# A change to a kernel

A Trainium2 kernel in Tile for eight cores. Each change is traced through the code before it is run; then its result is given, and at the end why.

## The inputs

From the reference program:

~~~python
kernel_name = 'mk_prb_d1_jaxref_r4_476f96'
~~~

The reference program's inputs, by name, type and shape, before any split over the cores:

~~~text
L0_attn_u: bfloat16 [1, 2048, 512]
L0_attn_in_proj_w: bfloat16 [2320, 512]
L0_attn_conv_w: bfloat16 [1280, 4]
L0_attn_conv_b: bfloat16 [1280]
L0_attn_dt_bias: bfloat16 [16]
L0_attn_A_log: bfloat16 [16]
L0_attn_D_skip: bfloat16 [16]
L0_attn_norm_w: bfloat16 [1024]
L0_attn_out_proj_w: bfloat16 [512, 1024]
L0_ffn_w_gate_router: bfloat16 [8, 512]
L0_ffn_w_gate_proj: bfloat16 [8, 192, 512]
L0_ffn_w_up_proj: bfloat16 [8, 192, 512]
L0_ffn_w_down_proj: bfloat16 [8, 512, 192]
~~~

## The kernel

This version passes the check below.

~~~python
import ml_dtypes
import numpy as np
from concourse import bass, mybir
from concourse.libnrt import (
    PhysicalAddress,
    get_dma_mask_from_physical,
    logical_to_physical_core_id,
)
bf16 = mybir.dt.bfloat16
f32 = mybir.dt.float32
u32 = mybir.dt.uint32
ET = mybir.EngineType
AF = mybir.ActivationFunctionType
OP = mybir.AluOpType
GROUPS = [list(range(8))]
PSUM = bass.MemoryType.PSUM
def input_shard_spec():
    return {}
def phys_of(arm, r):
    lg = arm.logical - arm.logical % 8 + r
    return logical_to_physical_core_id(lg, arm.node_id_4, trn_type="TRN2")
def consts():
    i = np.arange(128)
    cb = np.zeros((128, 648), np.float32)
    cb[:, 0:128] = np.eye(128)
    cb[:, 128:256] = 1.0 / 512
    cb[:, 256:384] = i[:, None] <= i[None, :]
    cb[:, 384:512] = 1.0
    cb[:, 512:640] = i[:, None] > i[None, :]
    cb[:, 640:648] = np.arange(8)
    flag = np.ones((8, 128), np.float32)
    flag[0] = 0.0
    return cb.astype(ml_dtypes.bfloat16), flag
def kernel(tc, ins, outs):
    nc = tc.nc
    V, S, G, T, SP = nc.vector, nc.scalar, nc.gpsimd, nc.tensor, nc.sync
    x = ins["L0_attn_u"][0]
    win = ins["L0_attn_in_proj_w"]
    out = outs[0][0]
    cbn, flagn = consts()
    cb_d = nc.inline_tensor(cbn, name="cb_d")
    flag_d = nc.inline_tensor(flagn, name="flag_d")
    with (
        tc.sbuf_pool(name="sb", bufs=1) as sb,
        tc.sbuf_pool(name="wk", bufs=3) as wk,
        tc.tile_pool(name="dram", bufs=1, space=bass.MemoryType.DRAM) as dr,
        tc.tile_pool(name="ps", bufs=4, space=PSUM) as ps,
        tc.tile_pool(name="pst", bufs=2, space=PSUM) as pst,
        tc.tile_pool(name="acc", bufs=2, space=PSUM) as accp,
        tc.manual_schedule(engines={ET.Activation, ET.DVE, ET.Pool, ET.PE, ET.SP}),
    ):
        S.preload_act_table_set("natural_log_exp_and_others")
        pid = SP.partition_id()
        cb = sb.tile([128, 648], bf16, name="cb")
        G.dma_start(out=cb[:], in_=cb_d[:])
        ident, o512, tri, ones, upp = (cb[:, i * 128 : i * 128 + 128] for i in range(5))
        iota8 = cb[:, 640:648]
        xT = sb.tile([128, 4, 272], bf16, name="xT")
        SP.dma_start_transpose(out=xT[:, :, 16:272], in_=x[bass.ds(pid * 256, 256), :])
        apid = S.partition_id()
        hx = sb.tile([12, 128], bf16, name="hx")
        S.dma_start(out=hx[:], in_=x[bass.ds(((apid + 7) % 8) * 256 + 253, 3), :].rearrange("t (k p) -> (t k) p", p=128))
        flag = sb.tile([128, 1], f32, name="flag")
        S.dma_start(out=flag[:], in_=flag_d[bass.ds(apid, 1), :].rearrange("a p -> p a"))
        rows = sb.tile([10, 768], bf16, name="rows")
        G.dma_start(out=rows[:, 0:512], in_=ins["L0_attn_conv_w"].rearrange("(m p) k -> m (p k)", p=128))
        G.dma_start(out=rows[:, 512:640], in_=ins["L0_attn_conv_b"].rearrange("(m p) -> m p", p=128))
        G.dma_start(out=rows[0:8, 640:768], in_=ins["L0_attn_norm_w"].rearrange("(m p) -> m p", p=128))
        bcl = sb.tile([128, 3, 16], bf16, name="bcl")
        for i, n in enumerate(["L0_attn_dt_bias", "L0_attn_A_log", "L0_attn_D_skip"]):
            G.dma_start(out=bcl[:, i, :], in_=ins[n][None, :].to_broadcast([128, 16]))
        wr = sb.tile([8, 512], bf16, name="wr")
        G.dma_start(out=wr[:], in_=ins["L0_ffn_w_gate_router"][:])
        def wT(name, src, r0, r1):
            t = sb.tile([128, 4, r1 - r0], bf16, name=name)
            SP.dma_start_transpose(out=t[:], in_=src[r0:r1, :])
            return t
        W1 = wT("W1", win, 2048, 2320)
        WX = [wT(f"WX{i}", win, 1024 + 512 * i, 1536 + 512 * i) for i in range(2)]
        WZ = wT("WZ", win, 0, 1024)
        xres = sb.tile([128, 2, 512], bf16, name="xres")
        wg_f = ins["L0_ffn_w_gate_proj"].rearrange("e f d -> (e f) d")
        wu_f = ins["L0_ffn_w_up_proj"].rearrange("e f d -> (e f) d")
        WG, WU = [], []
        for i in range(2):
            WG.append(wT(f"WG{i}", wg_f, 768 * i, 768 * i + 768))
            WU.append(wT(f"WU{i}", wu_f, 768 * i, 768 * i + 768))
        wd_f = ins["L0_ffn_w_down_proj"].rearrange("e d f -> (e d) f")
        WDA = sb.tile([128, 8, 512], bf16, name="WDA")
        SP.dma_start_transpose(out=WDA[:].rearrange("p e d -> p (e d)")[:, None, :], in_=wd_f[:, 0:128])
        WDB = sb.tile([128, 8, 512], bf16, name="WDB")
        SP.dma_start_transpose(out=WDB[:].rearrange("p e d -> p (e d)")[:, None, :], in_=wd_f[:, 64:192])
        WO = sb.tile([128, 8, 512], bf16, name="WO")
        SP.dma_start(out=xres[:], in_=x[bass.ds(pid * 256, 256), :].rearrange("(t p) d -> p t d", p=128))
        def pe_warm(n):
            for i in range(n):
                T.matmul(wps[:], lhsT=warm[:, 0:128], rhs=warm[:], start=True, stop=True)
        warm = sb.tile([128, 512], bf16, name="warm")
        V.memset(warm[:], 0.0)
        epsc = sb.tile([128, 1], f32, name="epsc")
        V.memset(epsc[:], 1e-5)
        mhalf = sb.tile([128, 1], f32, name="mhalf")
        V.memset(mhalf[:], -0.5)
        wps = accp.tile([128, 512], f32, tag="acc", name="wps")
        pe_warm(7)
        cwp = pst.tile([128, 40], bf16, tag="t", name="cwp")
        for k in range(4):
            T.transpose(cwp[:, k * 10 : k * 10 + 10], rows[:, k:512:4], ident[0:10, 0:10])
        pe_warm(1)
        cwf = sb.tile([128, 40], f32, name="cwf")
        V.tensor_copy(out=cwf[:], in_=cwp[:])
        dg = sb.tile([128, 10, 4, 128], bf16, name="dg")
        def mkdg(m, eng):
            for k in range(4):
                c = cwf[:, k * 10 + m : k * 10 + m + 1]
                if eng is S:
                    S.activation(out=dg[:, m, k, :], in_=ident, func=AF.Copy, scale=c)
                else:
                    eng.tensor_scalar(out=dg[:, m, k, :], in0=ident, scalar1=c, scalar2=1.0, op0=OP.mult, op1=OP.mult)
        hxp = pst.tile([128, 12], bf16, tag="t", name="hxp")
        T.transpose(hxp[:], hx[:], ident[0:12, 0:12])
        V.tensor_scalar(out=xT[:, :, 13:16], in0=hxp[:].rearrange("p (t k) -> p k t", t=3), scalar1=flag[:, 0:1], scalar2=None, op0=OP.mult)
        pe_warm(1)
        mean_ps = ps.tile([128, 512], f32, tag="mm", name="mean_ps")
        for k in range(4):
            T.matmul(mean_ps[:, 0:259], lhsT=o512, rhs=xT[:, k, 13:272], start=k == 0, stop=k == 3)
        mkdg(7, S)
        for m in (8, 9, 0, 1):
            mkdg(m, G)
        pe_warm(3)
        xc = sb.tile([128, 4, 259], bf16, name="xc")
        sq = sb.tile([128, 4, 259], bf16, name="sq")
        for k in range(4):
            V.tensor_tensor(out=xc[:, k, :], in0=xT[:, k, 13:272], in1=mean_ps[:, 0:259], op=OP.subtract)
            S.activation(out=sq[:, k, :], in_=xc[:, k, :], func=AF.Square)
        var_ps = ps.tile([128, 512], f32, tag="mm", name="var_ps")
        for k in range(4):
            T.matmul(var_ps[:, 0:259], lhsT=o512, rhs=sq[:, k, :], start=k == 0, stop=k == 3)
        vt_ps = pst.tile([128, 512], f32, tag="t", name="vt_ps")
        for tt in range(2):
            for k in range(4):
                T.matmul(vt_ps[:, tt : tt + 1], lhsT=sq[:, k, 3 + tt * 128 : 131 + tt * 128], rhs=o512[:, 0:1], start=k == 0, stop=k == 3)
        dps = pst.tile([128, 512], f32, tag="t", name="dps")
        for tt in range(2):
            for k in range(4):
                T.matmul(dps[:, tt * 16 : tt * 16 + 16], lhsT=xc[:, k, 3 + tt * 128 : 131 + tt * 128], rhs=W1[:, k, 256:272], start=k == 0, stop=k == 3)
        rstd = sb.tile([128, 259], f32, name="rstd")
        rtok = sb.tile([128, 2], f32, name="rtok")
        S.activation(out=rtok[:], in_=vt_ps[:, 0:2], func=AF.Ln, bias=epsc[:, 0:1])
        S.activation(out=rtok[:], in_=rtok[:], func=AF.Exp, scale=-0.5)
        S.activation(out=rstd[:], in_=var_ps[:, 0:259], func=AF.Ln, bias=epsc[:, 0:1])
        S.activation(out=rstd[:], in_=rstd[:], func=AF.Exp, scale=-0.5)
        xn = sb.tile([128, 4, 256], bf16, name="xn")
        for m in (5, 6):
            mkdg(m, V)
        raw = sb.tile([128, 10, 259], bf16, name="raw")
        def inproj(m):
            w, c = (W1, (m - 8) * 128) if m >= 8 else (WX[m // 4], (m % 4) * 128)
            p = accp.tile([128, 512], f32, tag="acc", name="ipp")
            for k in range(4):
                T.matmul(p[:, 0:259], lhsT=w[:, k, c : c + 128], rhs=xc[:, k, :], start=k == 0, stop=k == 3)
            return p
        def evac(m, p):
            V.tensor_tensor(out=raw[:, m, :], in0=p[:, 0:259], in1=rstd[:], op=OP.mult)
        bcf = sb.tile([128, 2, 16], f32, name="bcf")
        V.tensor_copy(out=bcf[:], in_=bcl[:, 0:2, :])
        eA = sb.tile([128, 16], f32, name="eA")
        S.activation(out=eA[:], in_=bcf[:, 1, :], func=AF.Exp)
        dv = sb.tile([128, 8, 32], f32, name="dv")
        u_, a_, dt_, cs_, w2_, w2p, r2, dec_ = (dv[:, i, :] for i in range(8))
        def th(a):
            return a.rearrange("p (t h) -> p t h", t=2)
        for tt in range(2):
            V.scalar_tensor_tensor(out=u_[:, tt * 16 : tt * 16 + 16], in0=dps[:, tt * 16 : tt * 16 + 16], scalar=rtok[:, tt : tt + 1], in1=bcf[:, 0, :], op0=OP.mult, op1=OP.add)
        V.scalar_tensor_tensor(out=a_, in0=u_, scalar=-1.0, in1=u_, op0=OP.mult, op1=OP.max)
        S.activation(out=a_, in_=a_, func=AF.Exp, scale=-1.0)
        S.activation(out=a_, in_=a_, func=AF.Ln, bias=1.0)
        p8 = inproj(8)
        p9 = inproj(9)
        evac(8, p8)
        V.scalar_tensor_tensor(out=dt_, in0=u_, scalar=0.0, in1=a_, op0=OP.max, op1=OP.add)
        dA = sb.tile([128, 32], f32, name="dA")
        V.scalar_tensor_tensor(out=th(dA[:]), in0=th(dt_), scalar=-1.0, in1=eA[:].unsqueeze(1).to_broadcast([128, 2, 16]), op0=OP.mult, op1=OP.mult)
        dAb = sb.tile([128, 32], bf16, name="dAb")
        V.tensor_copy(out=dAb[:], in_=dA[:])
        E = [sb.tile([128, 16, 128], bf16, name=f"E{i}") for i in range(2)]
        def dus(tt, q):
            r = []
            for i in range(4):
                h = tt * 16 + 4 * q + i
                dU = wk.tile([128, 128], bf16, name="dU", bufs=8)
                if i % 2:
                    G.tensor_scalar(out=dU[:], in0=upp, scalar1=dA[:, h : h + 1], scalar2=1.0, op0=OP.mult, op1=OP.mult)
                else:
                    V.tensor_scalar(out=dU[:], in0=upp, scalar1=dA[:, h : h + 1], scalar2=None, op0=OP.mult)
                r.append(dU)
            return r
        def decay(tt, q, r):
            sps = ps.tile([128, 512], f32, tag="mm", name="sps")
            for i in range(4):
                T.matmul(sps[:, i * 128 : i * 128 + 128], lhsT=r[i][:], rhs=tri, start=True, stop=True)
            S.activation(out=E[tt][:, 4 * q : 4 * q + 4, :].rearrange("p h l -> p (h l)"), in_=sps[:], func=AF.Exp)
        mkdg(4, S)
        evac(9, p9)
        p = inproj(0)
        Dt = sb.tile([128, 2, 16], f32, name="Dt")
        eb = sb.tile([128, 32], bf16, name="eb")
        for n in range(8):
            r = dus(n // 4, n % 4)
            pn = inproj(n + 1) if n < 7 else None
            evac(n, p)
            p = pn
            decay(n // 4, n % 4, r)
            if n == 1:
                cps = pst.tile([128, 512], f32, tag="t", name="cps")
                T.matmul(cps[:, 0:32], lhsT=tri, rhs=dAb[:], start=True, stop=True)
                T.matmul(cps[:, 32:64], lhsT=ones, rhs=dAb[:], start=True, stop=True)
                V.tensor_copy(out=cs_, in_=cps[:, 0:32])
                V.tensor_tensor(out=r2, in0=cps[:, 32:64], in1=cs_, op=OP.subtract)
                S.activation(out=eb[:], in_=cps[:, 0:32], func=AF.Exp)
                S.activation(out=Dt[:].rearrange("p t h -> p (t h)"), in_=cps[:, 32:64], func=AF.Exp)
                S.activation(out=dec_, in_=r2, func=AF.Exp)
            if n == 5:
                nbp = pst.tile([128, 18], bf16, tag="t", name="nbp")
                T.transpose(nbp[:, 0:10], rows[:, 512:640], ident[0:10, 0:10])
                T.transpose(nbp[:, 10:18], rows[0:8, 640:768], ident[0:8, 0:8])
                nbf = sb.tile([128, 18], f32, name="nbf")
                V.tensor_copy(out=nbf[:], in_=nbp[:])
                cbf, nwf = nbf[:, 0:10], nbf[:, 10:18]
        for m in (2, 3):
            mkdg(m, G)
        for k in range(4):
            G.tensor_tensor(out=xn[:, k, :], in0=xc[:, k, 3:259], in1=rstd[:, 3:259], op=OP.mult)
        S.preload_act_table_set("silu_and_others")
        def conv(m, o):
            p = ps.tile([128, 512], f32, tag="mm", name="cvp")
            for k in range(4):
                T.matmul(p[:, 0:256], lhsT=dg[:, m, k, :], rhs=raw[:, m, k : k + 256], start=k == 0, stop=k == 3)
            S.activation(out=o, in_=p[:, 0:256], func=AF.Silu, bias=cbf[:, m : m + 1])
        BC = sb.tile([128, 2, 256], bf16, name="BC")
        xsT = sb.tile([128, 8, 256], bf16, name="xsT")
        xs = sb.tile([128, 2, 1024], bf16, name="xs")
        xde = sb.tile([128, 3, 1024], bf16, name="xde")
        zs = sb.tile([128, 8, 256], bf16, name="zs")
        def hb8(ap):
            return ap.unsqueeze(2).to_broadcast([128, 8, 64])
        def h8(ap):
            return ap.rearrange("p (h q) -> p h q", h=8)
        def xtok(half, tt):
            hsl = slice(half * 512, half * 512 + 512)
            tp = pst.tile([128, 512], bf16, tag="t", name="xtp")
            for i in range(4):
                T.transpose(tp[:, i * 128 : i * 128 + 128], xsT[:, half * 4 + i, tt * 128 : tt * 128 + 128], ident)
            w = slice(tt * 16 + half * 8, tt * 16 + half * 8 + 8)
            S.activation(out=xs[:, tt, hsl], in_=tp[:], func=AF.Copy)
            V.tensor_tensor(out=h8(xde[:, tt, hsl]), in0=h8(xs[:, tt, hsl]), in1=hb8(wb[:, w]), op=OP.mult)
        def xdt(tt):
            xv = xs[:, tt, :].rearrange("p (h q) -> p h q", h=16)
            G.tensor_tensor(out=xv, in0=xv, in1=wb[:, 32 + tt * 16 : 48 + tt * 16].unsqueeze(2).to_broadcast([128, 16, 64]), op=OP.mult)
        def zproj(mm):
            p = ps.tile([128, 512], f32, tag="mm", name="zp")
            for j in range(2):
                m = mm * 2 + j
                for k in range(4):
                    T.matmul(p[:, j * 256 : j * 256 + 256], lhsT=WZ[:, k, m * 128 : m * 128 + 128], rhs=xn[:, k, :], start=k == 0, stop=k == 3)
            S.activation(out=zs[:, 2 * mm : 2 * mm + 2, :].rearrange("p m l -> p (m l)"), in_=p[:], func=AF.Silu)
        for m in (8, 9):
            conv(m, BC[:, m - 8, :])
        V.tensor_tensor(out=w2_, in0=dt_, in1=dec_, op=OP.mult)
        V.tensor_tensor(out=w2p[:, 0:16], in0=w2_[:, 0:16], in1=Dt[:, 1, :], op=OP.mult)
        V.tensor_copy(out=w2p[:, 16:32], in_=w2_[:, 16:32])
        wb = sb.tile([128, 80], bf16, name="wb")
        V.tensor_copy(out=wb[:, 0:32], in_=w2p)
        V.tensor_copy(out=wb[:, 32:64], in_=dt_)
        V.tensor_copy(out=wb[:, 64:80], in_=dec_[:, 0:16])
        etp = pst.tile([16, 256], bf16, tag="t", name="etp")
        for tt in range(2):
            T.transpose(etp[:, tt * 128 : tt * 128 + 128], eb[:, tt * 16 : tt * 16 + 16], ident)
        eT = sb.tile([16, 256], bf16, name="eT")
        V.tensor_copy(out=eT[:], in_=etp[:])
        e_d = dr.tile([16, 256], bf16, name="e_d")
        G.dma_start(out=e_d[:], in_=eT[:])
        Ce = sb.tile([128, 16, 256], bf16, name="Ce")
        WrT = sb.tile([128, 4, 9], bf16, name="WrT")
        wrp = pst.tile([128, 4, 8], bf16, tag="t", name="wrp")
        for k in range(4):
            T.transpose(wrp[:, k, :], wr[:, k * 128 : k * 128 + 128], ident[0:8, 0:8])
        V.tensor_copy(out=WrT[:, :, 0:8], in_=wrp[:])
        V.memset(WrT[:, :, 8:9], 1.0 / 512)
        for m in (0, 1):
            conv(m, xsT[:, m, :])
        Btok = sb.tile([128, 2, 128], bf16, name="Btok")
        CBm = sb.tile([128, 2, 128], bf16, name="CBm")
        btp = pst.tile([128, 256], bf16, tag="t", name="btp")
        for tt in range(2):
            T.transpose(btp[:, tt * 128 : tt * 128 + 128], BC[:, 0, tt * 128 : tt * 128 + 128], ident)
        V.tensor_copy(out=Btok[:].rearrange("p t n -> p (t n)"), in_=btp[:])
        cbp = pst.tile([128, 512], f32, tag="t", name="cbp")
        for tt in range(2):
            c = slice(tt * 128, tt * 128 + 128)
            T.matmul(cbp[:, c], lhsT=BC[:, 0, c], rhs=BC[:, 1, c], start=True, stop=True)
        V.tensor_tensor(out=CBm[:], in0=cbp[:, 0:256].rearrange("p (t l) -> p t l", t=2), in1=tri.unsqueeze(1).to_broadcast([128, 2, 128]), op=OP.mult)
        G.tensor_tensor(out=E[1][:], in0=E[1][:], in1=CBm[:, 1:2, :].to_broadcast([128, 16, 128]), op=OP.mult)
        for m in (2, 3):
            conv(m, xsT[:, m, :])
        rps = pst.tile([128, 512], f32, tag="t", name="rps")
        for k in range(4):
            T.matmul(rps[:, 0:8], lhsT=o512, rhs=WrT[:, k, 0:8], start=k == 0, stop=k == 3)
        for tt in range(2):
            c0 = 8 + tt * 9
            for k in range(4):
                T.matmul(rps[:, c0 : c0 + 9], lhsT=xT[:, k, 16 + tt * 128 : 144 + tt * 128], rhs=WrT[:, k, :], start=k == 0, stop=k == 3)
        rs = sb.tile([128, 64], f32, name="rs")
        V.tensor_copy(out=rs[:, 0:26], in_=rps[:, 0:26])
        rr = rs[:, 8:26].rearrange("p (t c) -> p t c", t=2)
        rt = sb.tile([128, 2, 64], f32, name="rt")
        ix = sb.tile([128, 2, 8], u32, name="ix")
        V.tensor_scalar(out=rt[:, :, 40:41], in0=rr[:, :, 8:9], scalar1=-512.0, scalar2=None, op0=OP.mult)
        for tt in range(2):
            V.scalar_tensor_tensor(out=rt[:, tt, 0:8], in0=rs[:, 0:8], scalar=rt[:, tt, 40:41], in1=rr[:, tt, 0:8], op0=OP.mult, op1=OP.add)
        for tt in range(2):
            V.max(out=rt[:, tt, 8:16], in_=rt[:, tt, 0:8])
        for tt in range(2):
            V.max_index(out=ix[:, tt, :], in_max=rt[:, tt, 8:16], in_values=rt[:, tt, 0:8])
        V.tensor_tensor(out=rt[:, :, 42:43], in0=rt[:, :, 9:10], in1=rt[:, :, 8:9], op=OP.subtract)
        V.tensor_tensor(out=rt[:, :, 42:43], in0=rt[:, :, 42:43], in1=rtok[:].unsqueeze(2), op=OP.mult)
        V.tensor_copy(out=rt[:, :, 16:18], in_=ix[:, :, 0:2])
        conv(4, xsT[:, 4, :])
        S.activation(out=rt[:, :, 43:44], in_=rt[:, :, 42:43], func=AF.Tanh, scale=0.5)
        xtok(0, 0)
        conv(5, xsT[:, 5, :])
        xtok(0, 1)
        conv(6, xsT[:, 6, :])
        conv(7, xsT[:, 7, :])
        V.tensor_scalar(out=rt[:, :, 44:45], in0=rt[:, :, 43:44], scalar1=-0.5, scalar2=0.5, op0=OP.mult, op1=OP.add)
        V.tensor_scalar(out=rt[:, :, 45:46], in0=rt[:, :, 43:44], scalar1=0.5, scalar2=0.5, op0=OP.mult, op1=OP.add)
        for q in range(2):
            o = rt[:, :, 24 + 8 * q : 32 + 8 * q]
            V.tensor_tensor(out=o, in0=iota8.unsqueeze(1).to_broadcast([128, 2, 8]), in1=rt[:, :, 16 + q : 17 + q].to_broadcast([128, 2, 8]), op=OP.is_equal)
        for q in range(2):
            o = rt[:, :, 24 + 8 * q : 32 + 8 * q]
            V.tensor_tensor(out=o, in0=o, in1=rt[:, :, 44 + q : 45 + q].to_broadcast([128, 2, 8]), op=OP.mult)
        wbf = sb.tile([128, 2, 8], bf16, name="wbf")
        V.tensor_tensor(out=wbf[:], in0=rt[:, :, 24:32], in1=rt[:, :, 32:40], op=OP.add)
        Dcf = sb.tile([128, 8], f32, name="Dcf")
        for i in range(2):
            V.tensor_copy(out=Dcf[64 * i : 64 * i + 64, :], in_=bcl[64 * i : 64 * i + 64, 2, i:16:2])
        xDz = sb.tile([128, 8, 256], bf16, name="xDz")
        for m in range(8):
            G.tensor_scalar(out=xDz[:, m, :], in0=xsT[:, m, :], scalar1=Dcf[:, m : m + 1], scalar2=1.0, op0=OP.mult, op1=OP.mult)
        zproj(0)
        xtok(1, 0)
        zproj(1)
        xtok(1, 1)
        wtp = accp.tile([8, 256], bf16, tag="acc", name="wtp")
        for tt in range(2):
            T.transpose(wtp[:, tt * 128 : tt * 128 + 128], wbf[:, tt, :], ident)
        wTt = sb.tile([8, 256], bf16, name="wTt")
        w_d = dr.tile([8, 256], bf16, name="w_d")
        wbc = sb.tile([128, 8, 256], bf16, name="wbc")
        send = sb.tile([128, 8, 132], bf16, name="send")
        Dal = sb.tile([128, 8, 2], f32, name="Dal")
        V.tensor_tensor(out=Dal[:], in0=Dt[:, 0, :].rearrange("p (s f) -> p s f", s=8), in1=Dt[:, 1, :].rearrange("p (s f) -> p s f", s=8), op=OP.mult)
        V.tensor_copy(out=send[:, :, 128:130], in_=Dal[:])
        V.tensor_tensor(out=send[:, :, 130:132], in0=Dal[:], in1=send[:, :, 128:130], op=OP.subtract)
        def state(half):
            hsl = slice(half * 512, half * 512 + 512)
            p = ps.tile([128, 512], f32, tag="mm", name="sp_")
            for tt in range(2):
                T.matmul(p[:], lhsT=Btok[:, tt, :], rhs=xde[:, tt, hsl], start=tt == 0, stop=tt == 1)
            S.activation(out=send[:, half * 4 : half * 4 + 4, 0:128], in_=p[:].rearrange("p (s f) -> p s f", s=4), func=AF.Copy)
        xdt(0)
        xdt(1)
        state(0)
        zproj(2)
        state(1)
        rcv = sb.tile([128, 8, 132], bf16, name="rcv")
        with tc.collective(replica_groups=GROUPS, shared_outs=[rcv[:]], sems=1) as cc:
            inc = cc.remote_dma_broadcast_einops(rcv[:], send[:], remote_sem=cc.sems[0], rearrange="R P S F -> S P R F")
            cc.wait_inc(cc.sems[0], inc, acquire=[rcv[:]])
        V.tensor_copy(out=wTt[:], in_=wtp[:])
        G.dma_start(out=Ce[:], in_=e_d[:].unsqueeze(0).to_broadcast([128, 16, 256]))
        G.dma_start(out=w_d[:], in_=wTt[:])
        G.dma_start(out=wbc[:], in_=w_d[:].unsqueeze(0).to_broadcast([128, 8, 256]))
        zproj(3)
        V.tensor_tensor(out=E[0][:], in0=E[0][:], in1=CBm[:, 0:1, :].to_broadcast([128, 16, 128]), op=OP.mult)
        hT = sb.tile([128, 12, 256], bf16, name="hT")
        st0 = sb.tile([128, 1024], f32, name="st0")
        def gu_mm(j):
            i, c = j // 6, (j % 6) * 128
            p = ps.tile([128, 512], f32, tag="mm", name="gup")
            for k in range(4):
                T.matmul(p[:, 0:256], lhsT=WG[i][:, k, c : c + 128], rhs=xn[:, k, :], start=k == 0, stop=k == 3)
            for k in range(4):
                T.matmul(p[:, 256:512], lhsT=WU[i][:, k, c : c + 128], rhs=xn[:, k, :], start=k == 0, stop=k == 3)
            sg = wk.tile([128, 256], bf16, name="sg", bufs=5)
            S.activation(out=sg[:], in_=p[:, 0:256], func=AF.Silu)
            return p, sg
        def gu_up(j, p, sg):
            V.tensor_tensor(out=hT[:, j, :], in0=sg[:], in1=p[:, 256:512], op=OP.mult)
        def gu_w(j):
            e0 = 2 * (j // 3)
            for q in range(2) if j % 3 == 1 else (j % 3 // 2,):
                c = slice(64 * q, 64 * q + 64) if j % 3 == 1 else slice(0, 128)
                V.tensor_tensor(out=hT[c, j, :], in0=hT[c, j, :], in1=wbc[c, e0 + q, :], op=OP.mult)
        def st0mm():
            for half in range(2):
                hsl = slice(half * 512, half * 512 + 512)
                p = accp.tile([128, 512], f32, tag="acc", name="sp0")
                T.matmul(p[:], lhsT=Btok[:, 0, :], rhs=xde[:, 2, hsl], start=True, stop=True)
                S.activation(out=st0[:, hsl], in_=p[:], func=AF.Copy)
        pre = sb.tile([128, 8, 128], f32, name="pre")
        preb = sb.tile([128, 8, 128], bf16, name="preb")
        Df = sb.tile([128, 8, 2], f32, name="Df")
        prv0 = sb.tile([128, 8, 128], bf16, name="prv0")
        V.memset(preb[:, 0, :], 0.0)
        G.tensor_tensor(out=xde[:, 2, :].rearrange("p (h q) -> p h q", h=16), in0=xs[:, 0, :].rearrange("p (h q) -> p h q", h=16),
                        in1=wb[:, 64:80].unsqueeze(2).to_broadcast([128, 16, 64]), op=OP.mult)
        pend = [gu_mm(j) for j in range(3)]
        for j in range(3):
            gu_up(j, *pend[j])
        V.tensor_tensor(out=Df[:], in0=rcv[:, :, 128:130], in1=rcv[:, :, 130:132], op=OP.add)
        V.tensor_copy(out=pre[:, 1, :], in_=rcv[:, 0, 0:128])
        for r in range(2, 8):
            for j in range(2):
                c = slice(j * 64, j * 64 + 64)
                V.scalar_tensor_tensor(out=pre[:, r, c], in0=pre[:, r - 1, c], scalar=Df[:, r - 1, j : j + 1], in1=rcv[:, r - 1, c], op0=OP.mult, op1=OP.add)
        V.tensor_copy(out=preb[:, 1:8, :], in_=pre[:, 1:8, :])
        with tc.collective(replica_groups=GROUPS, shared_outs=[prv0[:]], sems=1) as cc:
            inc = cc.remote_dma_broadcast_einops(prv0[:], preb[:], remote_sem=cc.sems[0], rearrange="R P S F -> S P R F")
            cc.wait_inc(cc.sems[0], inc, acquire=[prv0[:]])
        SP.dma_start_transpose(out=WO[:], in_=ins["L0_attn_out_proj_w"][:])
        for m in range(8):
            G.tensor_tensor(out=xDz[:, m, :], in0=xDz[:, m, :], in1=zs[:, m, :], op=OP.mult)
        G.tensor_tensor(out=Ce[:, :, 128:256], in0=Ce[:, :, 128:256], in1=BC[:, 1:2, 128:256].to_broadcast([128, 16, 128]), op=OP.mult)
        WDM = sb.tile([128, 4, 512], bf16, name="WDM")
        for j in range(3, 12):
            p, sg = gu_mm(j)
            if j == 4:
                st0mm()
            gu_up(j, p, sg)
            if 4 <= j < 8:
                V.tensor_copy(out=WDM[0:64, j - 4, :], in_=WDB[64:128, 2 * (j - 4), :])
                V.tensor_copy(out=WDM[64:128, j - 4, :], in_=WDA[0:64, 2 * (j - 4) + 1, :])
            if j == 5:
                V.tensor_tensor(out=Ce[:, :, 0:128], in0=Ce[:, :, 0:128], in1=BC[:, 1:2, 0:128].to_broadcast([128, 16, 128]), op=OP.mult)
            if j >= 6:
                gu_w(2 * (j - 6))
                gu_w(2 * (j - 6) + 1)
        prv1 = sb.tile([128, 1024], bf16, name="prv1")
        p0 = prv0[:].rearrange("p s f -> p (s f)")
        tmp = pre[:].rearrange("p r f -> p (r f)")
        for m in range(0, 8, 2):
            S.activation(out=WO[:, m, :], in_=WO[:, m, :], func=AF.Copy, scale=nwf[:, m : m + 1])
            V.tensor_scalar(out=WO[:, m + 1, :], in0=WO[:, m + 1, :], scalar1=nwf[:, m + 1 : m + 2], scalar2=None, op0=OP.mult)
        mx = sb.tile([128, 2, 512], f32, name="mx")
        fo = sb.tile([128, 2, 512], bf16, name="fo")
        g = sb.tile([128, 2, 8, 512], bf16, name="g")
        out_v = out.rearrange("(r t p) d -> t p r d", p=128, t=2)
        ybs = [sb.tile([128, 8, 128], bf16, name=f"yb{tt}") for tt in range(2)]
        def down(tt):
            p = accp.tile([128, 512], f32, tag="acc", name="dn")
            for j in range(12):
                i = j // 3
                w = (WDA[:, 2 * i, :], WDM[:, i, :], WDB[:, 2 * i + 1, :])[j % 3]
                T.matmul(p[:], lhsT=hT[:, j, tt * 128 : tt * 128 + 128], rhs=w, start=j == 0, stop=j == 11)
            V.tensor_tensor(out=mx[:, tt, :], in0=p[:], in1=xres[:, tt, :], op=OP.add)
        def yout(tt):
            ts_ = slice(tt * 128, tt * 128 + 128)
            pv = p0 if tt == 0 else prv1[:]
            yb = ybs[tt]
            yq = xde[:, tt, :].rearrange("p (m l) -> p m l", m=8)
            for half in range(2):
                msl = slice(half * 4, half * 4 + 4)
                p = ps.tile([128, 512], f32, tag="mm", name="yp")
                for h in range(half * 8, half * 8 + 8):
                    o = p[64 * (h % 2) : 64 * (h % 2) + 64, (h // 2 % 4) * 128 : (h // 2 % 4) * 128 + 128]
                    T.matmul(o, lhsT=xs[:, tt, h * 64 : h * 64 + 64], rhs=E[tt][:, h, :], start=True, stop=False)
                    T.matmul(o, lhsT=pv[:, h * 64 : h * 64 + 64], rhs=Ce[:, h, ts_], start=False, stop=True)
                V.tensor_tensor(out=yb[:, msl, :], in0=p[:].rearrange("p (m l) -> p m l", m=4), in1=zs[:, msl, ts_], op=OP.mult)
                V.tensor_tensor(out=yb[:, msl, :], in0=yb[:, msl, :], in1=xDz[:, msl, ts_], op=OP.add)
                S.activation(out=yq[:, msl, :], in_=yb[:, msl, :], func=AF.Square)
        def rms(tt):
            yq = xde[:, tt, :].rearrange("p (m l) -> p m l", m=8)
            ss = pst.tile([128, 512], f32, tag="t", name="ss")
            for m in range(8):
                T.matmul(ss[:, 0:1], lhsT=yq[:, m, :], rhs=ones[:, 0:1], start=m == 0, stop=m == 7)
            ssq = wk.tile([128, 2], f32, name="ssq", bufs=2)
            V.tensor_scalar(out=ssq[:, 1:2], in0=ss[:, 0:1], scalar1=1.0 / 1024, scalar2=1e-5, op0=OP.mult, op1=OP.add)
            G.tensor_tensor(out=ssq[:, 0:1], in0=ssq[:, 1:2], in1=mhalf[:], op=OP.pow)
            return ssq
        def final(tt, d0, d1, ssq):
            yb = ybs[tt]
            p = accp.tile([128, 512], f32, tag="acc", name="op")
            for m in range(8):
                T.matmul(p[:, 0 : d1 - d0], lhsT=yb[:, m, :], rhs=WO[:, m, d0:d1], start=m == 0, stop=m == 7)
            V.scalar_tensor_tensor(out=fo[:, tt, d0:d1], in0=p[:, 0 : d1 - d0], scalar=ssq[:, 0:1], in1=mx[:, tt, d0:d1], op0=OP.mult, op1=OP.add)
            with tc.collective(replica_groups=GROUPS, shared_outs=[g[:, tt, :, d0:d1]], sems=1, alternate_barrier_sems=True) as cc:
                for arm in tc.SwitchCoreId([ET.Pool], n=512):
                    me = arm.logical % 8
                    src, dst = phys_of(arm, me), phys_of(arm, 0)
                    pa = PhysicalAddress.from_phys(dst)
                    cc.remote_dma_fused([bass.RemoteDMATransfer(
                        dma_engine_mask=get_dma_mask_from_physical(src, dst), srcs=[fo[:, tt, d0:d1]],
                        dsts=[bass.Dst(g[:, tt, me, d0:d1], rid=pa.rid, pnc=pa.pnc, write_sem=cc.sems[0].sem)])])
                    if me == 0:
                        cc.wait_inc(cc.sems[0], sum(get_dma_mask_from_physical(phys_of(arm, q), dst).bit_count() for q in range(8)), acquire=[g[:, tt, :, d0:d1]])
            with tc.If(pid == 0):
                SP.dma_start(out=out_v[tt][:, :, d0:d1], in_=g[:, tt, :, d0:d1])
        yout(0)
        V.tensor_tensor(out=tmp.rearrange("p (h q) -> p h q", h=16), in0=p0.rearrange("p (h q) -> p h q", h=16),
                        in1=Dt[:, 0, :].unsqueeze(2).to_broadcast([128, 16, 64]), op=OP.mult)
        V.tensor_tensor(out=prv1[:], in0=tmp, in1=st0[:], op=OP.add)
        down(0)
        r0 = rms(0)
        final(0, 0, 512, r0)
        yout(1)
        down(1)
        r1 = rms(1)
        final(1, 0, 256, r1)
        final(1, 256, 512, r1)
~~~

## The check

Each version is built for the chip and then run in the instruction-level simulator with its race detector on. The run must end, and the outputs must be finite and agree with the reference within bounds. A version can fail by a data race, a semaphore race, a deadlock, NaN or inf, wrong values, a read of memory that it has not written, or a refusal by the build. The simulator fills memory that was never written with NaN and refuses most reads of bytes that still belong to an earlier tile. Tile gives a tile its slot at its first write; tiles of one tag take their slots in the order in which the code first writes them, while other ready work may be reordered; a deadlock over slots is found when the kernel is built.

## Change 1, to the kernel above

~~~diff
--- before.py
+++ after.py
@@ -88,10 +88,7 @@
         wd_f = ins["L0_ffn_w_down_proj"].rearrange("e d f -> (e d) f")
         WDA = sb.tile([128, 8, 512], bf16, name="WDA")
         SP.dma_start_transpose(out=WDA[:].rearrange("p e d -> p (e d)")[:, None, :], in_=wd_f[:, 0:128])
-        WDB = sb.tile([128, 8, 512], bf16, name="WDB")
-        SP.dma_start_transpose(out=WDB[:].rearrange("p e d -> p (e d)")[:, None, :], in_=wd_f[:, 64:192])
         WO = sb.tile([128, 8, 512], bf16, name="WO")
-        SP.dma_start(out=xres[:], in_=x[bass.ds(pid * 256, 256), :].rearrange("(t p) d -> p t d", p=128))
         def pe_warm(n):
             for i in range(n):
                 T.matmul(wps[:], lhsT=warm[:, 0:128], rhs=warm[:], start=True, stop=True)
@@ -231,6 +228,19 @@
             mkdg(m, G)
         for k in range(4):
             G.tensor_tensor(out=xn[:, k, :], in0=xc[:, k, 3:259], in1=rstd[:, 3:259], op=OP.mult)
+        WrT = sb.tile([128, 4, 9], bf16, name="WrT")
+        wrp = pst.tile([128, 4, 8], bf16, tag="t", name="wrp")
+        for k in range(4):
+            T.transpose(wrp[:, k, :], wr[:, k * 128 : k * 128 + 128], ident[0:8, 0:8])
+        V.tensor_copy(out=WrT[:, :, 0:8], in_=wrp[:])
+        V.memset(WrT[:, :, 8:9], 1.0 / 512)
+        rps = pst.tile([128, 512], f32, tag="t", name="rps")
+        for k in range(4):
+            T.matmul(rps[:, 0:8], lhsT=o512, rhs=WrT[:, k, 0:8], start=k == 0, stop=k == 3)
+        for tt in range(2):
+            c0 = 8 + tt * 9
+            for k in range(4):
+                T.matmul(rps[:, c0 : c0 + 9], lhsT=xT[:, k, 16 + tt * 128 : 144 + tt * 128], rhs=WrT[:, k, :], start=k == 0, stop=k == 3)
         S.preload_act_table_set("silu_and_others")
         def conv(m, o):
             p = ps.tile([128, 512], f32, tag="mm", name="cvp")
@@ -256,7 +266,7 @@
             V.tensor_tensor(out=h8(xde[:, tt, hsl]), in0=h8(xs[:, tt, hsl]), in1=hb8(wb[:, w]), op=OP.mult)
         def xdt(tt):
             xv = xs[:, tt, :].rearrange("p (h q) -> p h q", h=16)
-            G.tensor_tensor(out=xv, in0=xv, in1=wb[:, 32 + tt * 16 : 48 + tt * 16].unsqueeze(2).to_broadcast([128, 16, 64]), op=OP.mult)
+            V.tensor_tensor(out=xv, in0=xv, in1=wb[:, 32 + tt * 16 : 48 + tt * 16].unsqueeze(2).to_broadcast([128, 16, 64]), op=OP.mult)
         def zproj(mm):
             p = ps.tile([128, 512], f32, tag="mm", name="zp")
             for j in range(2):
@@ -266,6 +276,21 @@
             S.activation(out=zs[:, 2 * mm : 2 * mm + 2, :].rearrange("p m l -> p (m l)"), in_=p[:], func=AF.Silu)
         for m in (8, 9):
             conv(m, BC[:, m - 8, :])
+        rs = sb.tile([128, 64], f32, name="rs")
+        V.tensor_copy(out=rs[:, 0:26], in_=rps[:, 0:26])
+        rr = rs[:, 8:26].rearrange("p (t c) -> p t c", t=2)
+        rt = sb.tile([128, 2, 64], f32, name="rt")
+        ix = sb.tile([128, 2, 8], u32, name="ix")
+        V.tensor_scalar(out=rt[:, :, 40:41], in0=rr[:, :, 8:9], scalar1=-512.0, scalar2=None, op0=OP.mult)
+        for tt in range(2):
+            V.scalar_tensor_tensor(out=rt[:, tt, 0:8], in0=rs[:, 0:8], scalar=rt[:, tt, 40:41], in1=rr[:, tt, 0:8], op0=OP.mult, op1=OP.add)
+        for tt in range(2):
+            V.max(out=rt[:, tt, 8:16], in_=rt[:, tt, 0:8])
+        for tt in range(2):
+            V.max_index(out=ix[:, tt, :], in_max=rt[:, tt, 8:16], in_values=rt[:, tt, 0:8])
+        V.tensor_tensor(out=rt[:, :, 42:43], in0=rt[:, :, 9:10], in1=rt[:, :, 8:9], op=OP.subtract)
+        V.tensor_tensor(out=rt[:, :, 42:43], in0=rt[:, :, 42:43], in1=rtok[:].unsqueeze(2), op=OP.mult)
+        V.tensor_copy(out=rt[:, :, 16:18], in_=ix[:, :, 0:2])
         V.tensor_tensor(out=w2_, in0=dt_, in1=dec_, op=OP.mult)
         V.tensor_tensor(out=w2p[:, 0:16], in0=w2_[:, 0:16], in1=Dt[:, 1, :], op=OP.mult)
         V.tensor_copy(out=w2p[:, 16:32], in_=w2_[:, 16:32])
@@ -281,57 +306,7 @@
         e_d = dr.tile([16, 256], bf16, name="e_d")
         G.dma_start(out=e_d[:], in_=eT[:])
         Ce = sb.tile([128, 16, 256], bf16, name="Ce")
-        WrT = sb.tile([128, 4, 9], bf16, name="WrT")
-        wrp = pst.tile([128, 4, 8], bf16, tag="t", name="wrp")
-        for k in range(4):
-            T.transpose(wrp[:, k, :], wr[:, k * 128 : k * 128 + 128], ident[0:8, 0:8])
-        V.tensor_copy(out=WrT[:, :, 0:8], in_=wrp[:])
-        V.memset(WrT[:, :, 8:9], 1.0 / 512)
-        for m in (0, 1):
-            conv(m, xsT[:, m, :])
-        Btok = sb.tile([128, 2, 128], bf16, name="Btok")
-        CBm = sb.tile([128, 2, 128], bf16, name="CBm")
-        btp = pst.tile([128, 256], bf16, tag="t", name="btp")
-        for tt in range(2):
-            T.transpose(btp[:, tt * 128 : tt * 128 + 128], BC[:, 0, tt * 128 : tt * 128 + 128], ident)
-        V.tensor_copy(out=Btok[:].rearrange("p t n -> p (t n)"), in_=btp[:])
-        cbp = pst.tile([128, 512], f32, tag="t", name="cbp")
-        for tt in range(2):
-            c = slice(tt * 128, tt * 128 + 128)
-            T.matmul(cbp[:, c], lhsT=BC[:, 0, c], rhs=BC[:, 1, c], start=True, stop=True)
-        V.tensor_tensor(out=CBm[:], in0=cbp[:, 0:256].rearrange("p (t l) -> p t l", t=2), in1=tri.unsqueeze(1).to_broadcast([128, 2, 128]), op=OP.mult)
-        G.tensor_tensor(out=E[1][:], in0=E[1][:], in1=CBm[:, 1:2, :].to_broadcast([128, 16, 128]), op=OP.mult)
-        for m in (2, 3):
-            conv(m, xsT[:, m, :])
-        rps = pst.tile([128, 512], f32, tag="t", name="rps")
-        for k in range(4):
-            T.matmul(rps[:, 0:8], lhsT=o512, rhs=WrT[:, k, 0:8], start=k == 0, stop=k == 3)
-        for tt in range(2):
-            c0 = 8 + tt * 9
-            for k in range(4):
-                T.matmul(rps[:, c0 : c0 + 9], lhsT=xT[:, k, 16 + tt * 128 : 144 + tt * 128], rhs=WrT[:, k, :], start=k == 0, stop=k == 3)
-        rs = sb.tile([128, 64], f32, name="rs")
-        V.tensor_copy(out=rs[:, 0:26], in_=rps[:, 0:26])
-        rr = rs[:, 8:26].rearrange("p (t c) -> p t c", t=2)
-        rt = sb.tile([128, 2, 64], f32, name="rt")
-        ix = sb.tile([128, 2, 8], u32, name="ix")
-        V.tensor_scalar(out=rt[:, :, 40:41], in0=rr[:, :, 8:9], scalar1=-512.0, scalar2=None, op0=OP.mult)
-        for tt in range(2):
-            V.scalar_tensor_tensor(out=rt[:, tt, 0:8], in0=rs[:, 0:8], scalar=rt[:, tt, 40:41], in1=rr[:, tt, 0:8], op0=OP.mult, op1=OP.add)
-        for tt in range(2):
-            V.max(out=rt[:, tt, 8:16], in_=rt[:, tt, 0:8])
-        for tt in range(2):
-            V.max_index(out=ix[:, tt, :], in_max=rt[:, tt, 8:16], in_values=rt[:, tt, 0:8])
-        V.tensor_tensor(out=rt[:, :, 42:43], in0=rt[:, :, 9:10], in1=rt[:, :, 8:9], op=OP.subtract)
-        V.tensor_tensor(out=rt[:, :, 42:43], in0=rt[:, :, 42:43], in1=rtok[:].unsqueeze(2), op=OP.mult)
-        V.tensor_copy(out=rt[:, :, 16:18], in_=ix[:, :, 0:2])
-        conv(4, xsT[:, 4, :])
         S.activation(out=rt[:, :, 43:44], in_=rt[:, :, 42:43], func=AF.Tanh, scale=0.5)
-        xtok(0, 0)
-        conv(5, xsT[:, 5, :])
-        xtok(0, 1)
-        conv(6, xsT[:, 6, :])
-        conv(7, xsT[:, 7, :])
         V.tensor_scalar(out=rt[:, :, 44:45], in0=rt[:, :, 43:44], scalar1=-0.5, scalar2=0.5, op0=OP.mult, op1=OP.add)
         V.tensor_scalar(out=rt[:, :, 45:46], in0=rt[:, :, 43:44], scalar1=0.5, scalar2=0.5, op0=OP.mult, op1=OP.add)
         for q in range(2):
@@ -342,6 +317,41 @@
             V.tensor_tensor(out=o, in0=o, in1=rt[:, :, 44 + q : 45 + q].to_broadcast([128, 2, 8]), op=OP.mult)
         wbf = sb.tile([128, 2, 8], bf16, name="wbf")
         V.tensor_tensor(out=wbf[:], in0=rt[:, :, 24:32], in1=rt[:, :, 32:40], op=OP.add)
+        wtp = accp.tile([8, 256], bf16, tag="acc", name="wtp")
+        for tt in range(2):
+            T.transpose(wtp[:, tt * 128 : tt * 128 + 128], wbf[:, tt, :], ident)
+        wTt = sb.tile([8, 256], bf16, name="wTt")
+        V.tensor_copy(out=wTt[:], in_=wtp[:])
+        w_d = dr.tile([8, 256], bf16, name="w_d")
+        G.dma_start(out=w_d[:], in_=wTt[:])
+        wbc = sb.tile([128, 8, 256], bf16, name="wbc")
+        SP.dma_start(out=wbc[:], in_=w_d[:].unsqueeze(0).to_broadcast([128, 8, 256]))
+        WDB = sb.tile([128, 8, 512], bf16, name="WDB")
+        SP.dma_start_transpose(out=WDB[:].rearrange("p e d -> p (e d)")[:, None, :], in_=wd_f[:, 64:192])
+        SP.dma_start_transpose(out=WO[:], in_=ins["L0_attn_out_proj_w"][:])
+        SP.dma_start(out=xres[:], in_=x[bass.ds(pid * 256, 256), :].rearrange("(t p) d -> p t d", p=128))
+        for m in (0, 1):
+            conv(m, xsT[:, m, :])
+        Btok = sb.tile([128, 2, 128], bf16, name="Btok")
+        CBm = sb.tile([128, 2, 128], bf16, name="CBm")
+        btp = pst.tile([128, 256], bf16, tag="t", name="btp")
+        for tt in range(2):
+            T.transpose(btp[:, tt * 128 : tt * 128 + 128], BC[:, 0, tt * 128 : tt * 128 + 128], ident)
+        V.tensor_copy(out=Btok[:].rearrange("p t n -> p (t n)"), in_=btp[:])
+        cbp = pst.tile([128, 512], f32, tag="t", name="cbp")
+        for tt in range(2):
+            c = slice(tt * 128, tt * 128 + 128)
+            T.matmul(cbp[:, c], lhsT=BC[:, 0, c], rhs=BC[:, 1, c], start=True, stop=True)
+        V.tensor_tensor(out=CBm[:], in0=cbp[:, 0:256].rearrange("p (t l) -> p t l", t=2), in1=tri.unsqueeze(1).to_broadcast([128, 2, 128]), op=OP.mult)
+        G.tensor_tensor(out=E[1][:], in0=E[1][:], in1=CBm[:, 1:2, :].to_broadcast([128, 16, 128]), op=OP.mult)
+        for m in (2, 3):
+            conv(m, xsT[:, m, :])
+        conv(4, xsT[:, 4, :])
+        xtok(0, 0)
+        conv(5, xsT[:, 5, :])
+        xtok(0, 1)
+        conv(6, xsT[:, 6, :])
+        conv(7, xsT[:, 7, :])
         Dcf = sb.tile([128, 8], f32, name="Dcf")
         for i in range(2):
             V.tensor_copy(out=Dcf[64 * i : 64 * i + 64, :], in_=bcl[64 * i : 64 * i + 64, 2, i:16:2])
@@ -352,12 +362,6 @@
         xtok(1, 0)
         zproj(1)
         xtok(1, 1)
-        wtp = accp.tile([8, 256], bf16, tag="acc", name="wtp")
-        for tt in range(2):
-            T.transpose(wtp[:, tt * 128 : tt * 128 + 128], wbf[:, tt, :], ident)
-        wTt = sb.tile([8, 256], bf16, name="wTt")
-        w_d = dr.tile([8, 256], bf16, name="w_d")
-        wbc = sb.tile([128, 8, 256], bf16, name="wbc")
         send = sb.tile([128, 8, 132], bf16, name="send")
         Dal = sb.tile([128, 8, 2], f32, name="Dal")
         V.tensor_tensor(out=Dal[:], in0=Dt[:, 0, :].rearrange("p (s f) -> p s f", s=8), in1=Dt[:, 1, :].rearrange("p (s f) -> p s f", s=8), op=OP.mult)
@@ -369,20 +373,18 @@
             for tt in range(2):
                 T.matmul(p[:], lhsT=Btok[:, tt, :], rhs=xde[:, tt, hsl], start=tt == 0, stop=tt == 1)
             S.activation(out=send[:, half * 4 : half * 4 + 4, 0:128], in_=p[:].rearrange("p (s f) -> p s f", s=4), func=AF.Copy)
-        xdt(0)
-        xdt(1)
         state(0)
         zproj(2)
         state(1)
+        zproj(3)
+        for m in range(8):
+            G.tensor_tensor(out=xDz[:, m, :], in0=xDz[:, m, :], in1=zs[:, m, :], op=OP.mult)
         rcv = sb.tile([128, 8, 132], bf16, name="rcv")
         with tc.collective(replica_groups=GROUPS, shared_outs=[rcv[:]], sems=1) as cc:
             inc = cc.remote_dma_broadcast_einops(rcv[:], send[:], remote_sem=cc.sems[0], rearrange="R P S F -> S P R F")
             cc.wait_inc(cc.sems[0], inc, acquire=[rcv[:]])
-        V.tensor_copy(out=wTt[:], in_=wtp[:])
-        G.dma_start(out=Ce[:], in_=e_d[:].unsqueeze(0).to_broadcast([128, 16, 256]))
-        G.dma_start(out=w_d[:], in_=wTt[:])
-        G.dma_start(out=wbc[:], in_=w_d[:].unsqueeze(0).to_broadcast([128, 8, 256]))
-        zproj(3)
+        for tt in range(2):
+            G.dma_start(out=Ce[:, :, tt * 128 : tt * 128 + 128], in_=e_d[:, tt * 128 : tt * 128 + 128].unsqueeze(0).to_broadcast([128, 16, 128]))
         V.tensor_tensor(out=E[0][:], in0=E[0][:], in1=CBm[:, 0:1, :].to_broadcast([128, 16, 128]), op=OP.mult)
         hT = sb.tile([128, 12, 256], bf16, name="hT")
         st0 = sb.tile([128, 1024], f32, name="st0")
@@ -414,39 +416,35 @@
         Df = sb.tile([128, 8, 2], f32, name="Df")
         prv0 = sb.tile([128, 8, 128], bf16, name="prv0")
         V.memset(preb[:, 0, :], 0.0)
-        G.tensor_tensor(out=xde[:, 2, :].rearrange("p (h q) -> p h q", h=16), in0=xs[:, 0, :].rearrange("p (h q) -> p h q", h=16),
-                        in1=wb[:, 64:80].unsqueeze(2).to_broadcast([128, 16, 64]), op=OP.mult)
-        pend = [gu_mm(j) for j in range(3)]
-        for j in range(3):
-            gu_up(j, *pend[j])
-        V.tensor_tensor(out=Df[:], in0=rcv[:, :, 128:130], in1=rcv[:, :, 130:132], op=OP.add)
-        V.tensor_copy(out=pre[:, 1, :], in_=rcv[:, 0, 0:128])
-        for r in range(2, 8):
-            for j in range(2):
-                c = slice(j * 64, j * 64 + 64)
-                V.scalar_tensor_tensor(out=pre[:, r, c], in0=pre[:, r - 1, c], scalar=Df[:, r - 1, j : j + 1], in1=rcv[:, r - 1, c], op0=OP.mult, op1=OP.add)
-        V.tensor_copy(out=preb[:, 1:8, :], in_=pre[:, 1:8, :])
-        with tc.collective(replica_groups=GROUPS, shared_outs=[prv0[:]], sems=1) as cc:
-            inc = cc.remote_dma_broadcast_einops(prv0[:], preb[:], remote_sem=cc.sems[0], rearrange="R P S F -> S P R F")
-            cc.wait_inc(cc.sems[0], inc, acquire=[prv0[:]])
-        SP.dma_start_transpose(out=WO[:], in_=ins["L0_attn_out_proj_w"][:])
-        for m in range(8):
-            G.tensor_tensor(out=xDz[:, m, :], in0=xDz[:, m, :], in1=zs[:, m, :], op=OP.mult)
-        G.tensor_tensor(out=Ce[:, :, 128:256], in0=Ce[:, :, 128:256], in1=BC[:, 1:2, 128:256].to_broadcast([128, 16, 128]), op=OP.mult)
         WDM = sb.tile([128, 4, 512], bf16, name="WDM")
-        for j in range(3, 12):
+        for j in range(12):
             p, sg = gu_mm(j)
-            if j == 4:
+            if j == 7:
                 st0mm()
+            if j == 7:
+                V.tensor_tensor(out=Df[:], in0=rcv[:, :, 128:130], in1=rcv[:, :, 130:132], op=OP.add)
+                V.tensor_copy(out=pre[:, 1, :], in_=rcv[:, 0, 0:128])
+                for r in range(2, 8):
+                    for q in range(2):
+                        c = slice(q * 64, q * 64 + 64)
+                        V.scalar_tensor_tensor(out=pre[:, r, c], in0=pre[:, r - 1, c], scalar=Df[:, r - 1, q : q + 1], in1=rcv[:, r - 1, c], op0=OP.mult, op1=OP.add)
+                V.tensor_copy(out=preb[:, 1:8, :], in_=pre[:, 1:8, :])
+                with tc.collective(replica_groups=GROUPS, shared_outs=[prv0[:]], sems=1) as cc:
+                    inc = cc.remote_dma_broadcast_einops(prv0[:], preb[:], remote_sem=cc.sems[0], rearrange="R P S F -> S P R F")
+                    cc.wait_inc(cc.sems[0], inc, acquire=[prv0[:]])
+                G.tensor_tensor(out=Ce[:, :, 128:256], in0=Ce[:, :, 128:256], in1=BC[:, 1:2, 128:256].to_broadcast([128, 16, 128]), op=OP.mult)
             gu_up(j, p, sg)
-            if 4 <= j < 8:
-                V.tensor_copy(out=WDM[0:64, j - 4, :], in_=WDB[64:128, 2 * (j - 4), :])
-                V.tensor_copy(out=WDM[64:128, j - 4, :], in_=WDA[0:64, 2 * (j - 4) + 1, :])
-            if j == 5:
+            gu_w(j)
+            if j < 2:
+                xdt(j)
+            if j == 2:
+                V.tensor_tensor(out=xde[:, 2, :].rearrange("p (h q) -> p h q", h=16), in0=xs[:, 0, :].rearrange("p (h q) -> p h q", h=16),
+                                in1=wb[:, 64:80].unsqueeze(2).to_broadcast([128, 16, 64]), op=OP.mult)
+            if 3 <= j < 7:
+                V.tensor_copy(out=WDM[0:64, j - 3, :], in_=WDB[64:128, 2 * (j - 3), :])
+                V.tensor_copy(out=WDM[64:128, j - 3, :], in_=WDA[0:64, 2 * (j - 3) + 1, :])
+            if j == 8:
                 V.tensor_tensor(out=Ce[:, :, 0:128], in0=Ce[:, :, 0:128], in1=BC[:, 1:2, 0:128].to_broadcast([128, 16, 128]), op=OP.mult)
-            if j >= 6:
-                gu_w(2 * (j - 6))
-                gu_w(2 * (j - 6) + 1)
         prv1 = sb.tile([128, 1024], bf16, name="prv1")
         p0 = prv0[:].rearrange("p s f -> p (s f)")
         tmp = pre[:].rearrange("p r f -> p (r f)")
@@ -507,15 +505,15 @@
                         cc.wait_inc(cc.sems[0], sum(get_dma_mask_from_physical(phys_of(arm, q), dst).bit_count() for q in range(8)), acquire=[g[:, tt, :, d0:d1]])
             with tc.If(pid == 0):
                 SP.dma_start(out=out_v[tt][:, :, d0:d1], in_=g[:, tt, :, d0:d1])
+        down(0)
         yout(0)
         V.tensor_tensor(out=tmp.rearrange("p (h q) -> p h q", h=16), in0=p0.rearrange("p (h q) -> p h q", h=16),
                         in1=Dt[:, 0, :].unsqueeze(2).to_broadcast([128, 16, 64]), op=OP.mult)
         V.tensor_tensor(out=prv1[:], in0=tmp, in1=st0[:], op=OP.add)
-        down(0)
         r0 = rms(0)
         final(0, 0, 512, r0)
+        down(1)
         yout(1)
-        down(1)
         r1 = rms(1)
         final(1, 0, 256, r1)
         final(1, 256, 512, r1)
~~~

### Trace

1. Hunks in order.
   - WDB's transposing load and the xres load leave the early SP list.
   - WrT, `wrp` and `rps` (pst tag "t") move up behind xn.
   - `xdt` goes from G to V.
   - The rs/rt/ix block moves behind conv(8), conv(9).
   - The Tanh, routing weights, `wtp` (tag "acc"), wTt, w_d and wbc follow the e_d store. The wbc load is now on SP, followed there by WDB, WO and xres.
   - conv 0..7, btp, cbp and xtok come after that.
   - zproj(3) and the xDz*zs products precede collective 1, and the Ce load becomes two halves.
   - The gate/up loop runs 0..11, with `gu_w(j)`, `xdt`, xde[:,2], WDM, st0mm, the prefix chain and collective 2 inside it.
   - down precedes yout for both tt.

2. The pst ring has two slots. Before the moved block the first writes are cps (n==1) and nbp (n==5). Then wrp takes cps's slot, rps takes nbp's, etp takes wrp's, btp takes rps's, and cbp takes etp's.
   - Does any of these need a release that stands later on the waiting engine? cps is freed by the V copy and subtract and S's Exps at n==1. nbp is freed by `V.tensor_copy(out=nbf[:], in_=nbp[:])`. wrp is freed by the WrT copy, which V issues before anything that waits on etp.
   - rps is freed by `V.tensor_copy(out=rs[:, 0:26], in_=rps[:, 0:26])`, before V's eT copy. PE meets btp only after wtp. No cycle arises.

3. In rps, every group closes with `stop=k == 3` before the next group's start: columns 0:8, then 8:17, then 17:26. A later start clears the bank's written bits, but no closed group accumulates again, so the data stays.
   - The operands are ready: `wr` is a G load from the prologue, WrT[:,:,8:9] is set by the memset before the matmuls, and xT and o512 are old.

4. The Tanh chain: S runs conv8 Silu, conv9 Silu, then Tanh. Tanh waits for V's rt[:,:,42:43].
   - V gets there from rps and rtok without needing anything S issues after Tanh. V's `w2_` block needs dec_, from S at n==1.
   - V then copies eT, waiting for PE's etp transposes, which sit before wtp on PE. PE's wtp waits for wbf, which waits for Tanh. The chain runs forward throughout.
   - Tanh still runs under the set loaded by `S.preload_act_table_set("silu_and_others")`, with only Silu calls between.

5. wtp takes an "acc" slot. The previous holders were the ipp tiles, with all evacs issued in the n loop. `V.tensor_copy(out=wTt[:], in_=wtp[:])` now follows directly and frees it. The next two acc tiles are the sp0 pair at j==7, read by S copies.

6. wbc crosses queues: `G.dma_start(out=w_d[:], in_=wTt[:])` writes DRAM on one queue and `SP.dma_start(out=wbc[:], in_=w_d[:]...)` reads it on another. The Trainium skill's DMA page says a dependent DMA needs the first one's completion semaphore, and that a shared queue is no substitute.
   - w_d is `dr.tile(...)`, a tracked tile, so the read-after-write edge gives SP that wait. The old pair on one queue relied on the same edge.
   - Can SP stall for ever? G's w_d DMA waits for wTt on V. G's earlier items (dg, dU, xn, the e_d store) need V, S and PE work from before, and nothing from the SP loads placed behind wbc. It closes.

7. The SP loads behind wbc are WDB, WO, xres.
   - First reads: WDB in the WDM copies at j=3, WO in the nwf scaling after the loop, xres in `down`. All stand later in the code than the writer, under the same names.
   - The transposes now sit before collective 1 rather than around it. The skill's hang page warns of a transpose in flight with remote writes; Tile serialises transposes against collectives. The collective is later in program order and SP's transposes do not depend on it, so no cycle results. WO's transpose, formerly after collective 2, now has no collective before it.

8. xs order. `xtok` writes xs with an S copy, then forms xde[:,tt] from the unscaled xs. Would moving xdt to V scale xs too soon or too late?
   - xdt(0) is issued at j=0 and xdt(1) at j=1, both after the four xtok calls.
   - xde[:,2] = xs[:,0]*dec at j==2, after xdt(0), so it holds x*dt*dec as before. st0mm at j==7 reads it.
   - yout reads xs after the loop, scaled for both tt. The bf16 in-place product has identical in and out patterns.

9. Gate/up loop.
   - j=0: gu_mm takes one of 4 "mm" banks, S makes sg, V does gu_up, then `gu_w(0)` uses e0=0, q=0 over all 128 partitions. wbc comes from step 6.
   - j=1: two halves, q=0 and q=1, on partitions 0:64 and 64:128, all operands at the same starts.
   - j=11: e0=6, q=1. Each j gets gu_w once; formerly 2*(j-6) and +1 for j=6..11 also covered 0..11.
   - WDM: j=3..6 gives slots 0..3 with sources 0,2,4,6 of WDB and 1,3,5,7 of WDA, the same set as before.

10. j=7: gu_mm(7) holds a bank while V runs the prefix chain before gu_up(7).
   - Banks 4, 5, 6 were freed by earlier gu_up calls, so PE can run tiles 8, 9, 10 ahead and then waits. sg has 5 buffers. V's chain needs only rcv, so it reaches gu_up(7).
   - Names: the inner loops use r, q and c. `p` and `sg` are not rebound there, since st0mm's p is local. gu_up(7) gets the right tile.
   - Prefix indices: r=2 reads pre[:,1], Df[:,1], rcv[:,1]; r=7 reads pre[:,6], Df[:,6], rcv[:,6]. Unchanged. preb[:,0] was zeroed above.

11. Collective 1: send needs both `state` calls and Dal, all earlier. G's xDz products need zs from zproj(0..3), issued before. V's Df waits for rcv. Collective 2 needs preb from V and is met by each core in the same order, so the core-to-core pairing is kept.

12. Ce halves: destination [128,16,128] at column 0 or 128, source e_d columns broadcast to the same shape; together they cover 256 columns. The runs are 256 bytes, 2048 per DMA, or 128 per engine when spread over 16. Only speed suffers.
   - The multiply of 128:256 on G (j==7) and of 0:128 on V (j==8) both follow the loads, on disjoint columns.

13. Tail.
   - down(0) reads hT, WDM, WDA, WDB and xres, all written. The acc order sp0, sp0, dn, op, dn, op, op has each reader issued before the reuse that needs it.
   - yout(0) reads p0, Ce, E[0] (V product), xDz, zs. tmp overwrites pre after V's preb copy has read it. prv1 uses st0 from j==7 and precedes yout(1).
   - yq overwrites xde[:,tt] after the state matmuls, an edge that Tile tracks.

14. Space: the same named tiles with the same shapes; PSUM stays 4+2+2 = 8 banks.

15. Weighing: no step ends in a fault. The riskiest new access is the SP read of w_d after G's store, closed by the tracked DRAM tile; next is the relocated xs scaling, closed by xdt(0) at j=0 before xde[:,2] at j==2. The forecast is that the version passes.

Verdict before the run: it passes the check (chance of passing: 83 in 100).

### Result

The version passed the check.

## Why change 1 passed

A near version read memory that it had not written, or went out of bounds:

~~~text
concourse.bass_interp.WorkerFailure: Worker process crashed during simulation: 1 (exit code 1), 2 (exit code 1), 3 (exit code 1), 4 (exit code 1), 5 (exit code 1), 6 (exit code 1), 7 (exit code 1), 8 (exit code 1)
Worker 1 raised RuntimeError: Attempt to read data for sbuf tensor hT_739 (id: 100) accessed memory that's uninitialized
(The other workers' errors are in this exception's `raised`, and on stderr.)
~~~

From that version to this one:

~~~diff
--- before.py
+++ after.py
@@ -426,7 +426,7 @@
                 V.tensor_copy(out=pre[:, 1, :], in_=rcv[:, 0, 0:128])
                 for r in range(2, 8):
-                    for j in range(2):
-                        c = slice(j * 64, j * 64 + 64)
-                        V.scalar_tensor_tensor(out=pre[:, r, c], in0=pre[:, r - 1, c], scalar=Df[:, r - 1, j : j + 1], in1=rcv[:, r - 1, c], op0=OP.mult, op1=OP.add)
+                    for q in range(2):
+                        c = slice(q * 64, q * 64 + 64)
+                        V.scalar_tensor_tensor(out=pre[:, r, c], in0=pre[:, r - 1, c], scalar=Df[:, r - 1, q : q + 1], in1=rcv[:, r - 1, c], op0=OP.mult, op1=OP.add)
                 V.tensor_copy(out=preb[:, 1:8, :], in_=pre[:, 1:8, :])
                 with tc.collective(replica_groups=GROUPS, shared_outs=[prv0[:]], sems=1) as cc:
~~~

The place where the new code could most easily have broken is the prefix chain moved into `for j in range(12)`. It stands between `p, sg = gu_mm(j)` and `gu_up(j, p, sg)`, and the calls and tests that follow its block in that trip still use `j`. The line that keeps it right is `for q in range(2):`, with `c = slice(q * 64, q * 64 + 64)` and `Df[:, r - 1, q : q + 1]`. The rule is Python's: an inner loop that reuses a name leaves its last value behind.

The near version wrote `for j in range(2):` there. After the chain in trip 7, `j` is 1, so `gu_up(j, p, sg)` writes hT[:, 1, :] a second time and `gu_w(j)` weights slot 1. hT[:, 7, :] is never written, and `down(0)` reads it at j=7 as `lhsT=hT[:, j, tt * 128 : tt * 128 + 128]`. That fits the message, "sbuf tensor hT_739 ... uninitialized"; the message names the tensor but not the reader, which is likely that matmul. In the older kernel the same `for j in range(2):` stood outside the gate/up loop, and the following `for j in range(3, 12):` set `j` afresh.

The moved xs scaling also holds: xdt(0) runs at j=0, before xde[:,2] at j==2.

The trace in hindsight. The forecast was right. Step 10 decided it: "the inner loops use r, q and c" closes the very place where the near version failed, and it concludes that gu_up(7) gets the right tile. Its check was on `p` and `sg`; the name at risk was `j`, which its list of r, q, c covers.

Step 7 holds for program order: before the change WDB's transpose stood before collective 1 and WO's after it, so the transposes stood around it; only WO's moved across, and now both stand before it. Step 5 says too much with "all evacs issued in the n loop": `evac(8, p8)` and `evac(9, p9)` stand before that loop. The last two ipp tiles before wtp, 6 and 7, are evacuated inside it, so its conclusion stands.

The orders across queues in steps 6 and 7 rest on Tile's tracking; the pass settles those for the simulator, while on a chip they are not run.

To carry over. When straight-line code with its own small loop is moved into the body of another Python loop, check that the inner loop does not rebind the outer index, and follow each later use of that index in the same trip.
